# Fused Volterra convolution, convolutional self-attention cell and Hartley-domain mode mixing

A Trainium2 kernel in raw Bass, and a series of changes to it. Each change is traced through the code, then its result is given.

The kernel gives each engine its own hand-written program and orders the programs with counting semaphores. Queries and keys are split into two parts, written to `q_dram` and `k_dram`, and stacked from there by `stack_q` and `stack_k` into slots of `qst` and `kst`. All engines except the sync queue walk the same `plan`: max blocks go through the PSUM banks of `MAX_RING`, score tiles through `SCORE_RING`, and value products accumulate in the single bank of `O_RING`. The scalar engine writes exponentials into a ring of `PRING = 8` slots, which `expd` fills and `pv_done` frees. At each turn GpSimd copies the split maxima into rows of `qst` and counts them on `m_in`, which the first score of that half awaits.

## The inputs

The reference program's inputs, by name, type and shape:

~~~text
x: float32 [4, 32, 32, 32]
L0_conv_W1: float32 [288, 32]
L0_conv_W2: float32 [2592, 32]
L0_conv_bias_w: float32 [32, 1, 1]
L1_conv_weight: float32 [32, 32, 3, 3]
L1_conv_bias: float32 [32]
L2_conv_W_in: float32 [32, 32]
L2_conv_b_in: float32 [32]
L2_conv_Wq: float32 [4, 32, 32, 3, 3]
L2_conv_Wk: float32 [4, 32, 32, 3, 3]
L2_conv_Wv: float32 [4, 32, 32, 3, 3]
L2_conv_Wproj: float32 [4, 4, 32, 32]
L2_conv_b_gates: float32 [4, 32]
L2_conv_W_out: float32 [32, 32]
L2_conv_b_out: float32 [32]
L3_conv_weights1: float32 [32, 32, 32, 32]
~~~

## The kernel

This version passes the check below. Parts that the changes do not touch are left out, as marked.

~~~python
from contextlib import ExitStack
import numpy as np
import concourse.bass as bass
from concourse import mybir
F32 = mybir.dt.float32
BF16 = mybir.dt.bfloat16
I32 = mybir.dt.int32
F32R = mybir.dt.float32r
ACT = mybir.ActivationFunctionType
ALU = mybir.AluOpType
AX = mybir.AxisListType
P = 128
B, C, H, W = 4, 32, 32, 32
HW = H * W
HALF = HW // 2
WP = W + 2
NP = WP * WP
XPW = NP + 76
EPS = 1e-5
LINEAR = None
MAPS = [LINEAR, (0, 0), (0, 1), (1, 0), (1, 1), (1, -1), (2, 0), (0, 2), (1, 2), (1, -2), (2, 1), (2, -1), (2, 2), (2, -2)]
N_MAPS = len(MAPS)
PLANE = 386
TOP = 18 * WP
CUTS = ((0, TOP), (TOP, NP))
COL_TILES = 4
def tap_pair(d, py, px):
    dy, dx = d or (0, 0)
    qy, qx = py + dy, px + dx
    if not (0 <= qy <= 2 and 0 <= qx <= 2):
        return None
    return py * 3 + px, qy * 3 + qx
PAIRS = [(m, py, px) for m, d in enumerate(MAPS) for py in range(3) for px in range(3) if tap_pair(d, py, px)]
N_KEPT = 45
assert len(PAIRS) == 9 + N_KEPT
ROUNDS = [PAIRS[i:i + COL_TILES] for i in range(0, len(PAIRS), COL_TILES)]
VOLTERRA_SCALE = float(np.float32(1.0 / np.sqrt(N_KEPT)))
HEADS, HC = 4, 8
G = B * HEADS
KH = H - 2
KEYS = KH * KH
KHALF = KEYS // 2
DT = KEYS // P
KREST = KEYS - DT * P
KDIFF = KEYS
KW = KEYS + KHALF
K_RANGES = (slice(0, KHALF), slice(KDIFF, KW), slice(KHALF, KEYS))
PARTS = 2
HALF_TILES = HALF // P
SLOTS = G // 2
ROW_TILE = P // 2
STACK = PARTS * PARTS * HC
M_ROW = STACK + 1
MAX_ROWS = STACK + 1
S_ROWS = M_ROW + PARTS
ROWS_OF_MAX = HEADS * HALF_TILES
EXP_UNITS = HEADS * DT + 1
PRING = 8
GATES = (0, 2, 3)
SCORE_RING = (0, 1, 2)
MAX_RING = (3, 4, 5, 6)
O_RING = (7,)
XIN_BANKS = (0, 1, 2, 6, 3, 4, 5, 7)
PIECES = (slice(0, HALF), slice(HALF, HALF + HALF // 2), slice(HALF + HALF // 2, HW))
GATE_BANKS = ((3, 4, 5), (3, 4, 5), (0, 1, 2))
OUT_BANKS = (4, 7, 6)
MODES = 32
KG = MODES // 4
FIRST_AHEAD = 16
BLOCKS_PER_STEP = 4.5
STEP = 's0 X s1 X s2 X V s3 X'
REST_STEP = 's0 X V'
MOVED = 4
REPLICAS = [(what, j, n, engine) for j in range(2)
            for what, n, engine in (("k", 0, "act"), ("q", 0, "dve"), ("k", 1, "act"), ("k", 2, "dve"))]
ORDER_OF_MAX = [(2 * j + u) * HALF_TILES + qt for j in range(2) for qt in range(HALF_TILES) for u in range(2)]
WINDOW_AT = {(2, 5): "mean", (2, 9): "value", (2, 13): "gate"}
PAIRED = (0, 3, 6)
INTERLEAVE = True
MODE_STAGES = [(k2, lh) for k2 in range(2) for lh in range(2)]
POOL_MODES = 2
WM_PIECES = 4
WM_COLS = KG * MODES * C // WM_PIECES
def attention_plan():
    stream, i = [], 0
    def put(kind, *rest):
        nonlocal i
        stream.append((kind, i, *rest))
        i += 1
    for r in REPLICAS[:4]:
        put("replica", *r)
    group = []
    for s in range(2 * B):
        for p, a in enumerate(ORDER_OF_MAX):
            if s == 0 and p == 4:
                for r in REPLICAS[4:]:
                    put("replica", *r)
            kinds = ("diff", "first") if s < 1 or p % 8 in PAIRED else ("first", "second")
            group.append([("max", s, a, kind) for kind in kinds])
            if p % 2:
                for items in (zip(*group) if INTERLEAVE else group):
# ... lines 102 to 108 left out
    for at in [at for at, item in enumerate(stream) if item[0] == "turn"]:
        n = min(MOVED, len(stream) - 1 - at)
        moved = stream[at + 1:at + 1 + n] + [stream[at]]
        numbers = sorted(item[1] for item in moved)
        stream[at:at + 1 + n] = [(item[0], k, *item[2:]) for item, k in zip(moved, numbers)]
    plan = []
    def take(n):
        while n > 0 and stream:
            item = stream.pop(0)
            plan.append(item)
            if item[0] != "split":
                n -= 1
# ... lines 121 to 128 left out
    for s in range(2 * B):
        for t in range(DT + 1):
            pattern = (STEP if t < DT else REST_STEP).split()
            n0 = s * EXP_UNITS + t * HEADS
            due += BLOCKS_PER_STEP * (1.0 if t < DT else 0.6)
            taken = places = 0
            for what in pattern:
                if what[0] == "s":
                    plan.append(("score", n0 + int(what[1])))
                elif what[0] == "V":
                    if prev:
# ... lines 140 to 145 left out
            due -= taken
            if prev and prev[1] == DT:
                later += [(step, ("read", prev[0])), (step + 1, ("write", prev[0]))]
                if prev[0] == 2 * B - 2:
# ... lines 150 to 161 left out
CONSTS = {}
def _place(names):
    at = 0
    for name, n in names:
        CONSTS[name] = (at, n)
        at += n
    return at
N_FIRST = _place([("l0w", len(PAIRS) * 32), ("l0bias", 1)])
N_CONST = N_FIRST
# ... lines 171 to 177 left out
def build(nc, x, consts, wmodes, out):
    ctx = ExitStack()
    with ctx:
        def sb(name, shape, dt=F32):
            return ctx.enter_context(nc.sbuf_tensor(name, shape, dt))
        def sem(name):
            return ctx.enter_context(nc.semaphore(name))
# ... lines 185 to 192 left out
        base_a = nc.sbuf_base
        arena_a = sb("arena_a", [P, G * HALF + SLOTS * KW])
        base_b = nc.sbuf_base
        arena_b = sb("arena_b", [P, PRING * HALF + B * HW + KG * MODES * C])
        vt = sb("vt", [P, DT, G, 32])
        vrest = sb("vrest", [P, B, P])
# ... lines 199 to 210 left out
        zeros = sb("zeros", [P, 512], BF16)
        def c_(name, r0=0, r1=P):
            at, n = CONSTS[name]
            return cst[r0:r1, at:at + n]
        maps = arena_a[:, 0:N_MAPS * NP].rearrange("p (m n) -> p m n", n=NP)
        def over(base, name, words, shape):
            return nc.alloc_sbuf_tensor_at(name, [P] + shape, F32R, offset=base + 4 * words)[:]
        qst = over(base_a, "qst", 0, [2, SLOTS, HALF])
        kst = over(base_a, "kst", G * HALF, [SLOTS, KW])
        krest = over(base_c, "krest", 0, [SLOTS, P])
        mcols = over(base_c, "mcols", SLOTS * P + 3 * P, [P])
        mt_sb = over(base_c, "mt_sb", SLOTS * P + 4 * P, [P])[0:2 * ROWS_OF_MAX]
        assert SLOTS * P + 5 * P <= CONSTS["l0bias"][0]
        qst_f, kst_f, mt_f = (r.bitcast(F32) for r in (qst, kst, mt_sb))
        TMP = G * HALF
        l1s = cst[0:96, SLOTS * P:SLOTS * P + 3 * P].rearrange("p (s m) -> p s m", s=3)
        xm = arena_a[:, 0:8192].rearrange("p (n m) -> p n m", m=64)
        tmp3 = arena_a[:, TMP:TMP + 6 * HW].rearrange("p (t n) -> p t n", n=HW)
# ... lines 229 to 247 left out
        kparts_f, qparts_f = kparts.bitcast(F32), qparts.bitcast(F32)
        probs = arena_b[:, 0:PRING * HALF].rearrange("p (s n) -> p s n", n=HALF)
        attn = arena_b[:, PRING * HALF:PRING * HALF + B * HW].rearrange("p (b n) -> p b n", b=B)
        wm = arena_b[:, PRING * HALF + B * HW:]
        y1 = arena_b[:, 0:4 * HW]
        z1 = arena_b[:, 4 * HW:6 * HW]
        ps = ctx.enter_context(nc.psum_tensor("ps", [P, 8, 512], F32))
        def banks(i, n=2):
            return ps[:, i:i + n, :].rearrange("p a n -> p (a n)")
        q_dram = nc.dram_tensor("q_scratch", [PARTS, 2, HC, G, HALF], F32, kind="Internal").ap()
        k_dram = nc.dram_tensor("k_scratch", [PARTS, HC, G, KW], F32, kind="Internal").ap()
# ... lines 259 to 282 left out
        xin_dve = sem("xin_dve")
        xin_ready = sem("xin_ready")
        q_done = sem("q_done")
        k_done = sem("k_done")
# ... lines 287 to 304 left out
        fixed_ready = sem("fixed_ready")
        rest_zeroed = sem("rest_zeroed")
        rest_ready = sem("rest_ready")
        mcols_zeroed = sem("mcols_zeroed")
        rep_act = sem("rep_act")
        rep_dve = sem("rep_dve")
        max_scored = sem("max_scored")
        max_read = sem("max_read")
        max_relu = sem("max_relu")
        m_split = sem("m_split")
        m_in = sem("m_in")
        pattern_set = sem("pattern_set")
        pattern_in = sem("pattern_in")
        kd_written = sem("kd_written")
        qd_written = [sem("qd_written0"), sem("qd_written1")]
        k_in = [sem(f"k_in{i}") for i in range(1, 3)]
        q_in = [sem(f"q_in{i}") for i in range(1, 4)]
        scored = sem("scored")
        expd = sem("expd")
        pv_done = sem("pv_done")
        o_read = sem("o_read")
        o_summed = sem("o_summed")
        o_scaled = sem("o_scaled")
        attn_ready = sem("attn_ready")
        gate_done = sem("gate_done")
        gate_act = sem("gate_act")
        cell_ready = sem("cell_ready")
        cell_act = sem("cell_act")
        h_ready = sem("h_ready")
        wout_done = sem("wout_done")
        x3_ready = sem("x3_ready")
        xm_zeroed = sem("xm_zeroed")
# ... lines 337 to 354 left out
        def interior(ap):
            return ap[:, WP + 1:WP + 1 + 32 * WP].rearrange("p (y x) -> p y x", x=WP)[:, :, 0:W]
        def window(image, py, px, y0, ny, nx):
            rows = image[:, (y0 + py) * WP:(y0 + py + ny) * WP].rearrange("p (y x) -> p y x", x=WP)
            return rows[:, :, px:px + nx]
        plan = attention_plan()
        def block_bank(i):
            return MAX_RING[i % len(MAX_RING)]
# ... lines 363 to 369 left out
        for item in plan:
            if item[0] == "split":
                split_after[item[1]] = vector_reads
            elif item[0] in ("window", "turn") or (item[0] == "max" and item[4] != "diff"):
                vector_reads += 1
                blocks_read[item[1]] = (max_read, vector_reads)
# ... lines 376 to 389 left out
        partner = {}
        for (s, a, kind), i in block_of.items():
            if kind == "diff":
                partner[i] = block_of[s, a, "first"]
                partner[block_of[s, a, "first"]] = i
        first_kind = {}
        for item in plan:
            if item[0] == "max" and item[3] == 0:
                first_kind.setdefault(item[2], item[4])
        turn_of = {item[2]: item[1] for item in plan if item[0] == "turn"}
        def piece_bank(bank, p):
            return ps[:, bank, 0:PIECES[p].stop - PIECES[p].start]
        def first_of_pair(i):
            return partner[i]
        def mode_part(engine, k2, lh, g, part):
            rows = slice(32 * g, 32 * g + 32)
            half = slice(lh * MODES, (lh + 1) * MODES)
            dst = xm[rows].rearrange("p (jh k l) (jl m) -> p jh k (l jl) m", jh=2, k=2, jl=2)[
                :, :, k2, half, 8 * g + 4 * part:8 * g + 4 * part + 4]
            v = tmp3[rows, 4, :].rearrange("p (jh k n b) -> p jh k n b", jh=2, k=2, b=B)[:, :, k2, half]
            u = tmp3[rows, 3, :].rearrange("p (jh k n b) -> p jh k n b", jh=2, k=2, b=B)[:, :, k2, half]
            return engine.tensor_tensor(dst, v, u, ALU.subtract if part else ALU.add)
        def xin_bank(n):
            return ps[0:96, XIN_BANKS[n], :].rearrange("p (y x) -> p y x", x=W)
        def xin_slot(n):
            e, b = divmod(n, B)
            return xst[0:96, b, 16 * e * WP:16 * (e + 1) * WP].rearrange("p (y x) -> p y x", x=WP)[:, :, 1:1 + W]
        @block.sync
        def _(sp):
            for e in range(2):
                half = slice(e * HALF, (e + 1) * HALF)
                sp.dma_start(xa[:, half], x[:, half]).then_inc(x_loaded[e], 16)
            sp.dma_start(cst[:, 0:N_FIRST], consts[:, 0:N_FIRST]).then_inc(first_loaded, 16)
            sp.dma_start(cst[:, N_FIRST:N_CONST], consts[:, N_FIRST:N_CONST]).then_inc(consts_loaded, 16)
            sp.wait_ge(l0_half, 2)
            sp.wait_ge(pattern_set, 1)
            for u in range(2):
                r0 = ROW_TILE * u + STACK
                sp.dma_start(kst_f[r0:r0 + 1 + PARTS, 2:SLOTS, :],
                             pattern_f.unsqueeze(1).to_broadcast([1 + PARTS, SLOTS - 2, KW])
                             ).then_inc(pattern_in, 16)
            zero_words = HALF // 2
            for u in range(2):
                r0 = ROW_TILE * u + STACK
                sp.dma_start(qst_f.rearrange("p e s n -> p (e s n)")[r0:r0 + 32, 2 * HALF:].rearrange(
                    "p (a n) -> p a n", n=zero_words), zeros[r0:r0 + 32, :].bitcast(F32).unsqueeze(1).to_broadcast(
                        [32, (G - 2) * 2, zero_words])).then_inc(pattern_in, 16)
            def stack_k(i, s0, s1):
                for u in range(2):
                    for v in range(PARTS):
                        r0 = ROW_TILE * u + PARTS * HC * v
                        src = k_dram.rearrange("t c (s u) n -> u (t c) s n", u=2)[u][:, s0:s1]
                        sp.dma_start(kst_f[r0:r0 + PARTS * HC, s0:s1, :], src).then_inc(k_in[i], 16)
            def stack_q(i, e, s0, s1):
                for u in range(2):
                    for v in range(PARTS):
                        src = q_dram[v, e].rearrange("c (s u) n -> u c s n", u=2)[u][:, s0:s1]
                        for t in range(PARTS):
                            r0 = ROW_TILE * u + HC * (PARTS * v + t)
                            sp.dma_start(qst_f[r0:r0 + HC, e, s0:s1, :], src).then_inc(q_in[i], 16)
            sp.wait_ge(k_high, 3)
            sp.dma_start(k_dram[0].rearrange("c g n -> g c n"), kparts_f[:, 0, 0:KW]).then_inc(kd_written, 16)
            sp.wait_ge(k_low, 3)
            sp.dma_start(k_dram[1].rearrange("c g n -> g c n"), kparts_f[:, 1, 0:KW]).then_inc(kd_written, 16)
            for v, ready in enumerate((q_high, q_low)):
                sp.wait_ge(ready, 1)
                sp.dma_start(q_dram[v, 0].rearrange("c g n -> g c n"), qparts_f[:, v, 0:HALF]).then_inc(qd_written[0], 16)
            sp.wait_ge(kd_written, PARTS * 16)
            stack_k(0, 2, 4)
            sp.wait_ge(qd_written[0], PARTS * 16)
            stack_q(0, 0, 2, 4)
            for v, ready in enumerate((q_high, q_low)):
                sp.wait_ge(ready, 2)
                sp.dma_start(q_dram[v, 1].rearrange("c g n -> g c n"), qparts_f[:, v, HALF:HW]).then_inc(qd_written[1], 16)
            stack_k(1, 4, SLOTS)
            stack_q(1, 0, 4, SLOTS)
            sp.wait_ge(qd_written[1], PARTS * 16)
            sp.wait_ge(m_in, 2 * 16)
            stack_q(2, 1, 0, SLOTS)
            sp.wait_ge(pattern_in, 4 * 16)
            sp.wait_ge(max_scored, last_replica + 1)
            for k in range(WM_PIECES):
                cols = slice(k * WM_COLS, (k + 1) * WM_COLS)
                sp.wait_ge(m_in, 2 * 16 * (k + 1))
                sp.dma_start(wm[:, cols], wmodes[:, cols]).then_inc(wm_loaded, 16)
            for e in range(2):
                half = slice(e * HALF, (e + 1) * HALF)
                sp.wait_ge(res_ready, e + 1)
                sp.dma_start(out[:, half], xb[:, half]).then_inc(stored, 16)
            sp.wait_ge(stored, 2 * 16)
        @block.gpsimd
        def _(pool):
            nc.gpsimd.memset(zeros[:], 0.0).then_inc(zeros_ready, 1)
            nc.gpsimd.memset(minus_half[:], -0.5).then_inc(zeros_ready, 1)
# ... lines 484 to 487 left out
            def rsqrt(n):
                pool.wait_ge(var_ready, n + 1)
                nc.gpsimd.tensor_tensor(small[:, 3:4], small[:, 2:3], minus_half[:], ALU.pow).then_inc(rsqrt_done, 1)
                pool.wait_ge(rsqrt_done, n + 1)
# ... lines 492 to 497 left out
            for i in range(2):
                nc.gpsimd.tensor_copy(krest[:, i * SLOTS // 2:(i + 1) * SLOTS // 2].rearrange("p s m -> p (s m)"), zeros[:]
                                      ).then_inc(rest_zeroed, 1)
            pool.wait_ge(consts_loaded, 16)
            nc.gpsimd.tensor_copy(pattern_f, c_("mrows", 0, 1 + PARTS).to_broadcast([1 + PARTS, KW])
                                  ).then_inc(pattern_set, 1)
            rsqrt(1)
            pool.wait_ge(consts_loaded, 16)
            nc.gpsimd.tensor_copy(select[0:32].rearrange("p a j s m -> p (a j s m)"),
                                  cst[0:32, CONSTS["selk"][0]:CONSTS["ident"][0]]).then_inc(fixed_ready, 1)
            nc.gpsimd.tensor_copy(ident_r[:], c_("ident")).then_inc(fixed_ready, 1)
            nc.gpsimd.tensor_copy(mcols[:], zeros[:, 0:P]).then_inc(mcols_zeroed, 1)
            rsqrt(2)
            pool.wait_ge(xin_act, 2)
            pool.wait_ge(xin_dve, 2)
            nc.gpsimd.memset(xst[0:32, :, 0:WP], 0.0).then_inc(xin_ready, 1)
            pool.wait_ge(xin_act, 4)
            pool.wait_ge(xin_dve, 4)
            pool.wait_ge(xin_ready, 1)
            nc.gpsimd.memset(xst[64:96, :, (H - 1) * WP:H * WP], 0.0).then_inc(xin_ready, 1)
            pool.wait_ge(vt_ready, 2 + HEADS)
            pool.wait_ge(xin_ready, 2)
            nc.gpsimd.memset(vt[:, :, :, HC:HC + 1], 1.0).then_inc(vt_zeroed, 1)
            for h in range(HEADS):
                pool.wait_ge(vt_zeroed, 3 + h)
                nc.gpsimd.memset(vrest[32 * h:32 * h + KREST, :, 32 * h + HC:32 * h + HC + 1], 1.0
                                 ).then_inc(vt_zeroed, 1)
            pool.wait_ge(rest_zeroed, 2)
            pool.wait_ge(vt_zeroed, 3 + HEADS)
            rests = [0]
            def rest_tiles(b):
                for u in range(2):
                    r = slice(ROW_TILE * u, ROW_TILE * u + S_ROWS)
                    nc.gpsimd.tensor_tensor(
                        krest[r, 2 * b:2 * b + 2, :].rearrange("p s (h k) -> p s h k", h=HEADS)[:, :, :, 0:KREST],
                        kst[r, 2 * b:2 * b + 2, DT * P:KEYS].unsqueeze(2).to_broadcast([S_ROWS, 2, HEADS, KREST]),
                        c_("hmask", r.start, r.stop).rearrange("p (s h) -> p s h", s=2).unsqueeze(3).to_broadcast(
                            [S_ROWS, 2, HEADS, KREST]), ALU.mult).then_inc(rest_ready, 1)
                rests[0] += 2
                pool.wait_ge(rest_ready, rests[0])
            pool.wait_ge(rep_act, replicated[1][0])
            pool.wait_ge(rep_dve, replicated[1][1])
            rest_tiles(0)
            pool.wait_ge(pattern_in, 4 * 16)
            for item in plan:
                if item[0] == "turn":
                    s = item[2]
                    e, b = divmod(s, B)
                    pool.wait_ge(*blocks_read[item[1]])
                    for u in range(2):
                        r0 = ROW_TILE * u + M_ROW
                        n = PARTS * 2 * HALF_TILES
                        pool.dma_start(qst_f[r0:r0 + PARTS, e, 2 * b:2 * b + 2, :].rearrange("p s n -> p (s n)"),
                                       mt_f[n * u:n * (u + 1), :]).then_inc(m_in, 16)
                    if 1 <= s < B:
                        pool.wait_ge(k_in[min(s, 2) - 1], 4 * 16)
                        rest_tiles(s)
                elif item[0] == "read" and item[1] < 2 * B - 1:
                    n = item[1]
                    pool.wait_ge(o_summed, n + 1)
                    if n >= 2:
                        pool.wait_ge(attn_ready, n - 1)
                    nc.gpsimd.tensor_tensor(on[:, n % 2, :].rearrange("p (a c) -> p a c", c=32),
                                            ot[:, n % 2, :].rearrange("p (a c) -> p a c", c=32),
                                            rden[:, n % 2, :, None].to_broadcast([P, 16, 32]),
                                            ALU.mult).then_inc(o_scaled, 1)
            pool.wait_ge(scored, 2 * B * EXP_UNITS)
            nc.gpsimd.memset(arena_a[:, 0:8192], 0.0).then_inc(xm_zeroed, 1)
            rsqrt(3)
            pool.wait_ge(tu_ready, 8)
            pool.wait_ge(xm_zeroed, 1)
# ... lines 569 to 574 left out
        def _(act):
            act.wait_ge(padded, 1)
            for n0, n1 in CUTS:
                nc.scalar.activation(maps[:, 0, n0:n1], xp[:, n0:n1], ACT.Copy).then_inc(act_map, 1)
                nc.scalar.activation(maps[:, 1, n0:n1], xp[:, n0:n1], ACT.Square, scale=VOLTERRA_SCALE ** 0.5
                                     ).then_inc(act_map, 1)
            for e in range(2):
# ... lines 582 to 603 left out
            for item in plan:
                if item[0] == "score":
                    n = item[1]
                    act.wait_ge(scored, n + 1)
                    if n >= PRING:
                        old_half, old = divmod(n - PRING, EXP_UNITS)
                        act.wait_ge(pv_done, old_half * (DT + 1) + old // HEADS + 1)
                    nc.scalar.activation(probs[:, n % PRING, :], ps[:, SCORE_RING[n % len(SCORE_RING)], :], ACT.Exp).then_inc(expd, 1)
                elif item[0] == "max" and item[4] == "diff":
                    i = item[1]
                    d = diffs.index(i)
# ... lines 615 to 617 left out
                    nc.scalar.activation(relus[:, d % 3, :], ps[:, block_bank(i), 0:KHALF], ACT.Relu
                                         ).then_inc(max_relu, 1)
                elif item[0] == "replica" and item[5] == "act":
                    _, i, what, j, n, _ = item
                    act.wait_ge(max_scored, i + 1)
# ... lines 623 to 647 left out
        def _(dve):
            chain = [0]
            norms = [0]
            def link(ins):
                chain[0] += 1
                ins.then_inc(dve_step, 1)
                dve.wait_ge(dve_step, chain[0])
            def norm(src, dst):
                link(nc.vector.bn_stats(stats[:, 0:6], src[:, 0:HALF]))
                link(nc.vector.bn_stats(stats[:, 6:12], src[:, HALF:HW]))
                return norm_from_stats(src, dst)
            def norm_from_stats(src, dst):
                link(nc.vector.bn_aggr(small[:, 0:2], stats[:, :].rearrange("p (a b) -> p a b", b=6)))
                mean, var, v, y, t, nh = (small[:, i:i + 1] for i in range(6))
                nc.vector.tensor_scalar(nh, var, EPS, -0.5, ALU.add, ALU.mult).then_inc(dve_step, 1)
                chain[0] += 1
                nc.vector.tensor_scalar(v, var, EPS, None, ALU.add).then_inc(var_ready, 1)
                norms[0] += 1
                dve.wait_ge(rsqrt_done, norms[0])
                dve.wait_ge(dve_step, chain[0])
                link(nc.vector.scalar_tensor_tensor(t, y, nh, y, ALU.mult, ALU.mult))
                link(nc.vector.scalar_tensor_tensor(y, t, 1.5, y, ALU.add, ALU.mult))
                return nc.vector.tensor_scalar(dst, src3(src, dst), mean, y, ALU.subtract, ALU.mult)
            def src3(src, dst):
                return src.rearrange("p (y x) -> p y x", x=W) if len(dst.shape) == 3 else src
            for e in range(2):
                dve.wait_ge(x_loaded[e], 16)
# ... lines 675 to 677 left out
            dve.wait_ge(padded, 1)
            for n0, n1 in CUTS:
                for m, (dy, dx) in list(enumerate(MAPS))[2:]:
                    at = dy * WP + dx
                    nc.vector.scalar_tensor_tensor(maps[:, m, n0:n1], xp[:, n0:n1], VOLTERRA_SCALE,
                                                   xp[:, at + n0:at + n1], ALU.mult, ALU.mult).then_inc(map_ready, 1)
            for e in range(2):
                dve.wait_ge(l0_half, e + 1)
# ... lines 686 to 744 left out
            def split_max(s):
                dve.wait_ge(max_read, split_after[s])
                link(nc.vector.tensor_reduce(negm[:], mx[:], AX.X, ALU.max, negate=True))
                if s > 0:
                    dve.wait_ge(max_scored, turn_of[s - 1] + 1)
                else:
                    dve.wait_ge(mcols_zeroed, 1)
                of_m = mcols[:, 0:2 * ROWS_OF_MAX].rearrange("p (u v j t) -> p v j u t", u=2, v=PARTS, j=2)
                high, low = of_m[:, 0], of_m[:, 1]
                whole = negm[:].rearrange("p (j u t) -> p j u t", j=2, u=2)
                link(nc.vector.tensor_copy(high, whole))
                nc.vector.tensor_tensor(low, whole, high, ALU.subtract).then_inc(m_split, 1)
            dve.wait_ge(l1_read, 4)
            for item in plan:
# ... lines 759 to 783 left out
                elif item[0] == "turn":
                    _, i, s = item
                    dve.wait_ge(max_scored, i + 1)
                    if s > 0:
                        dve.wait_ge(m_in, 2 * 16 * s)
                    nc.vector.tensor_copy(mt_sb[:], ps[0:2 * ROWS_OF_MAX, block_bank(i), 0:P]).then_inc(max_read, 1)
                elif item[0] == "window":
# ... lines 791 to 876 left out
            for i in range(2):
                src = banks(4 + 2 * i).rearrange("p (b c k jl) -> p b k jl c", b=B, c=C, jl=2)
                dst = tmp3[:, 3 + i, :].rearrange("p (k l jl b) -> p b k jl l", b=B, l=MODES, jl=2)
                for b in range(B):
                    if b % 2 == 0:
                        dve.wait_ge(cols_done, 2 * i + b // 2 + 1)
                    nc.vector.transpose(dst[:, b], src[:, b]).then_inc(tu_ready, 1)
            dve.wait_ge(tu_ready, 8)
            dve.wait_ge(xm_zeroed, 1)
# ... lines 886 to 911 left out
        def _(pe):
            mm = nc.tensor.matmul
            def keep_clock(bank, n):
                for _ in range(n):
                    mm(ps[:, bank, :], zeros[:, 0:P], zeros[:], start=True, stop=True)
# ... lines 917 to 971 left out
            for n in range(2 * B):
# ... lines 973 to 977 left out
                last.then_inc(xin_done, 1)
            def conv_tap(banks_of, weights, rows, cols, first, signal, e, px):
                ny = rows // 2
                for b in range(B):
                    last = mm(ps[32 * b:32 * b + 32, banks_of[e], 0:ny * cols].rearrange("p (y x) -> p y x", x=cols),
                              weights[:, px, :], window(xst[:, b, :], first, first + px, ny * e, ny, cols),
                              start=(px == 0), stop=(px == 2))
                if px == 2:
                    last.then_inc(signal, 1)
# ... lines 987 to 990 left out
            for e in range(2):
                pe.wait_ge(xin_ready, e + 1)
                for px in range(3):
                    conv_tap((0, 1), qkv[:, 1], KH, KH, 1, k_done, e, px)
            for px in range(3):
                conv_tap((2, 7), qkv[:, 0], H, W, 0, q_done, 0, px)
            def ring_bank(i):
                if i >= len(MAX_RING):
                    pe.wait_ge(*blocks_read[i - len(MAX_RING)])
                return block_bank(i)
            def replica(i, what, j, n):
                bank = ring_bank(i)
                r = images[0]
                if what == "k":
                    pe.wait_ge(k_low, n + 1)
                    for u in range(PARTS):
                        last = mm(ps[:, bank, 0:KHALF], select[r, 0, j, u], kparts[r, u, K_RANGES[n]],
                                  start=(u == 0), stop=(u == 1))
                else:
                    pe.wait_ge(q_low, n + 1)
                    for v in range(PARTS):
                        last = mm(ps[:, bank, :], select[r, 1, j, v], qparts[r, v, n * HALF:(n + 1) * HALF],
                                  start=(v == 0), stop=(v == 1))
                last.then_inc(max_scored, 1)
            def of_window(i, what):
# ... lines 1016 to 1029 left out
                last.then_inc(max_scored, 1)
            def turn_values(part):
                if part == 0:
                    pe.wait_ge(vs_ready, 1)
                    pe.wait_ge(q_low, 2)
# ... lines 1035 to 1042 left out
                last.then_inc(vt_done, 1)
            def max_block(i, s, a, kind):
                bank = ring_bank(i)
                e, b = divmod(s, B)
                h, qt = divmod(a, HALF_TILES)
                j, u = divmod(h, 2)
                r = slice(ROW_TILE * u, ROW_TILE * u + MAX_ROWS)
                at = {"first": 0, "second": KHALF, "diff": KDIFF}[kind]
                mm(ps[:, bank, 0:KHALF], qst[r, e, 2 * b + j, qt * P:(qt + 1) * P], kst[r, 2 * b + j, at:at + KHALF],
                   start=True, stop=True).then_inc(max_scored, 1)
            def turn_maxima(i, s):
                bank = ring_bank(i)
                pe.wait_ge(m_split, s + 1)
                mm(ps[:, bank, 0:P], mcols[:], ident_r[:], start=True, stop=True).then_inc(max_scored, 1)
            def score_tile(n):
# ... lines 1058 to 1062 left out
                if i == 0:
                    pe.wait_ge(m_in, 2 * 16 * (half + 1))
                if i < HEADS * DT:
                    t, h = divmod(i, HEADS)
                    j, u = divmod(h, 2)
                    r = slice(ROW_TILE * u, ROW_TILE * u + S_ROWS)
                    last = mm(ps[:, bank, :], kst[r, 2 * b + j, t * P:(t + 1) * P], qst[r, e, 2 * b + j, :],
                              start=True, stop=True)
                else:
                    if half < B:
                        pe.wait_ge(rest_ready, 2 * (b + 1))
                    for j in range(2):
                        last = mm(ps[:, bank, :], krest[:, 2 * b + j, :], qst[:, e, 2 * b + j, :],
                                  start=(j == 0), stop=(j == 1))
                last.then_inc(scored, 1)
            def values(half, t, part):
                cols = {"": slice(0, HALF), "0": slice(0, HALF // 2), "1": slice(HALF // 2, HALF)}[part]
                n0 = half * EXP_UNITS + t * HEADS
                bank = O_RING[half % len(O_RING)]
                if t == 0 and half >= len(O_RING):
                    pe.wait_ge(o_read, half - len(O_RING) + 1)
                if t < DT:
                    pe.wait_ge(expd, n0 + HEADS)
                    for h in range(HEADS):
                        last = mm(ps[32 * h:32 * h + 32, bank, cols], vt[:, t, half % B * HEADS + h, :],
                                  probs[:, (n0 + h) % PRING, cols], start=(t == 0), stop=False,
                                  skip_group_check=True)
                else:
                    pe.wait_ge(expd, n0 + 1)
                    last = mm(ps[:, bank, cols], vrest[:, half % B, :], probs[:, n0 % PRING, cols], start=False,
                              stop=True, skip_group_check=True)
                if part != "0":
                    last.then_inc(pv_done, 1)
            proj = c_("proj").rearrange("p (s o) -> p s o", o=32)
            windows = {item[2]: item[1] for item in plan if item[0] == "window"}
            pe.wait_ge(fixed_ready, 2)
            for item in plan:
                if item[0] == "max":
                    _, _, s, a, kind = item
                    if s == 0 and a % (2 * HALF_TILES) == 0 and kind == "diff":
                        for what, n in (("q", 0), ("k", 0), ("k", 1)):
                            pe.wait_ge(*copied[a // (2 * HALF_TILES), what, n])
                    elif s in (1, 2) and a == 0 and kind == first_kind[s]:
                        pe.wait_ge(pattern_in, 4 * 16)
                        pe.wait_ge(k_in[s - 1], 4 * 16)
                        pe.wait_ge(q_in[s - 1], 8 * 16)
                    elif s == B and a == 0 and kind == first_kind[s]:
                        pe.wait_ge(q_in[2], 8 * 16)
                    max_block(*item[1:])
                elif item[0] == "replica":
                    replica(*item[1:5])
                elif item[0] == "window":
                    of_window(*item[1:])
                elif item[0] == "conv":
                    _, what, e, px = item
                    if what == "q":
                        conv_tap((2, 7), qkv[:, 0], H, W, 0, q_done, e, px)
                    else:
                        if (e, px) == (0, 0):
                            pe.wait_ge(k_low, 3)
                        conv_tap((0, 1), qkv[:, 2], KH, KH, 1, v_done, e, px)
                elif item[0] == "vt":
                    turn_values(item[1])
# ... lines 1126 to 1166 left out
            for i, m in enumerate(("mt", "mrt")):
                pe.wait_ge(t2_ready, i + 1)
                src = tmp3[:, 1 + i, :].rearrange("p (c k) -> p c k", k=MODES)
                for b in range(B):
                    for g in range(4):
                        dst = ps[32 * g:32 * g + 32, 4 + 2 * i + b // 2, (b % 2) * 256:(b % 2 + 1) * 256]
                        last = mm(dst.rearrange("p (c k) -> p c k", k=KG), c_(m)[:, 32 * b:32 * b + 32],
                                  src[:, :, KG * g:KG * (g + 1)], start=True, stop=True)
                    if b % 2:
                        last.then_inc(cols_done, 1)
# ... lines 1177 to 1210 left out
def transform_matrix(n):
    if n == 1:
        return np.ones((1, 1), np.float32)
    m = transform_matrix(n // 2)
    k = np.arange(n // 2)
    cas = (np.cos(2 * np.pi * k / n) + np.sin(2 * np.pi * k / n)).astype(np.float32)[:, None]
    even = np.zeros((n // 2, n), np.float32)
    even[:, 0::2] = m
    odd = np.zeros((n // 2, n), np.float32)
    odd[:, 1::2] = m
    return np.concatenate([even + cas * odd, even - cas * odd], axis=0)
def blocks(m):
    out = np.zeros((P, P), np.float32)
    for b in range(B):
        out[32 * b:32 * b + 32, 32 * b:32 * b + 32] = m
    return out
def layout_consts(i):
    c = np.zeros((P, N_CONST), np.float32)
    def put(name, value, rows=P):
        at, n = CONSTS[name]
        c[0:rows, at:at + n] = np.asarray(value).reshape(rows, n)
# ... lines 1232 to 1237 left out
    put("l0w", np.tile(l0, (B, 1, 1)))
    put("l0bias", np.tile(np.asarray(i["L0_conv_bias_w"]).reshape(32), B))
# ... lines 1240 to 1248 left out
    put("l1bias", np.tile(np.asarray(i["L1_conv_bias"]), B))
    put("win", blocks(np.asarray(i["L2_conv_W_in"]).T))
    put("bin", np.tile(np.asarray(i["L2_conv_b_in"]), B))
    qkv = np.stack([np.asarray(i["L2_conv_" + n])[0] for n in ("Wq", "Wk", "Wv")])
    put("qkv", qkv.transpose(3, 2, 0, 4, 1), 96)
    put("v2w", np.tile(np.asarray(i["L2_conv_Wv"])[2].reshape(32, C, 9).transpose(1, 2, 0), (B, 1, 1)))
    wproj = np.asarray(i["L2_conv_Wproj"])[list(GATES)]
    proj = np.zeros((HEADS, 32, 3, 32), np.float32)
    proj[:, 0:HC] = wproj[:, 0].reshape(3, 32, HEADS, HC).transpose(2, 3, 0, 1)
    put("proj", proj)
    put("proj2", np.tile(wproj[:, 2].transpose(2, 0, 1), (B, 1, 1)))
    put("gbias", np.tile(np.asarray(i["L2_conv_b_gates"])[list(GATES)].T, (B, 1)))
    put("wout", blocks(np.asarray(i["L2_conv_W_out"]).T))
    put("bout", np.tile(np.asarray(i["L2_conv_b_out"]), B))
# ... lines 1263 to 1283 left out
    put("jsum", np.tile(np.eye(32, dtype=np.float32), (4, 1)))
# ... lines 1285 to 1293 left out
def kernel(**inputs):
# ... lines 1295 to 1301 left out
    args = [nc.dram_tensor(n, a.shape, F32, kind="ExternalInput").ap() for n, a in arrays.items()]
    out = nc.dram_tensor("out", [P, HW], F32, kind="ExternalOutput").ap()
# ... lines 1304 to 1307 left out
~~~

## The check

Each version is built for the chip and then run in the instruction-level simulator with its race detector on. The run must end, and the outputs must be finite and agree with the reference within bounds. A version can fail by a data race (a PSUM bank conflict among them), a semaphore race, a deadlock, NaN or inf, wrong values, a read of memory that it has not written, or a refusal by the build. The simulator fills memory that was never written with NaN and refuses most reads of bytes that still belong to an earlier tile.

## Change 1, to the kernel above

~~~diff
--- before.py
+++ after.py
@@ -317,8 +317,8 @@
         pattern_in = sem("pattern_in")
         kd_written = sem("kd_written")
         qd_written = [sem("qd_written0"), sem("qd_written1")]
-        k_in = [sem(f"k_in{i}") for i in range(1, 3)]
-        q_in = [sem(f"q_in{i}") for i in range(1, 4)]
+        k_in = [sem(f"k_in{i}") for i in range(1, B)]
+        q_in = [sem(f"q_in{i}") for i in range(1, B + 1)]
         scored = sem("scored")
         expd = sem("expd")
         pv_done = sem("pv_done")
@@ -456,8 +456,6 @@
                 sp.dma_start(q_dram[v, 0].rearrange("c g n -> g c n"), qparts_f[:, v, 0:HALF]).then_inc(qd_written[0], 16)
             sp.wait_ge(kd_written, PARTS * 16)
             stack_k(0, 2, 4)
-            sp.wait_ge(qd_written[0], PARTS * 16)
-            stack_q(0, 0, 2, 4)
             for v, ready in enumerate((q_high, q_low)):
                 sp.wait_ge(ready, 2)
                 sp.dma_start(q_dram[v, 1].rearrange("c g n -> g c n"), qparts_f[:, v, HALF:HW]).then_inc(qd_written[1], 16)
@@ -515,8 +513,18 @@
             pool.wait_ge(xin_dve, 4)
             pool.wait_ge(xin_ready, 1)
             nc.gpsimd.memset(xst[64:96, :, (H - 1) * WP:H * WP], 0.0).then_inc(xin_ready, 1)
+            def stack_q(i, e, s0, s1):
+                for u in range(2):
+                    for v in range(PARTS):
+                        src = q_dram[v, e].rearrange("c (s u) n -> u c s n", u=2)[u][:, s0:s1]
+                        for t in range(PARTS):
+                            r0 = ROW_TILE * u + HC * (PARTS * v + t)
+                            pool.dma_start(qst_f[r0:r0 + HC, e, s0:s1, :], src).then_inc(q_in[i], 16)
+            pool.wait_ge(xin_ready, 2)
+            pool.wait_ge(qd_written[0], PARTS * 16)
+            stack_q(0, 0, 2, 4)
+            stack_q(1, 0, 4, 6)
             pool.wait_ge(vt_ready, 2 + HEADS)
-            pool.wait_ge(xin_ready, 2)
             nc.gpsimd.memset(vt[:, :, :, HC:HC + 1], 1.0).then_inc(vt_zeroed, 1)
             for h in range(HEADS):
                 pool.wait_ge(vt_zeroed, 3 + h)
@@ -549,8 +557,13 @@
                         n = PARTS * 2 * HALF_TILES
                         pool.dma_start(qst_f[r0:r0 + PARTS, e, 2 * b:2 * b + 2, :].rearrange("p s n -> p (s n)"),
                                        mt_f[n * u:n * (u + 1), :]).then_inc(m_in, 16)
+                    if s == 0:
+                        pool.wait_ge(m_in, 2 * 16)
+                        stack_q(2, 0, 6, SLOTS)
+                        pool.wait_ge(qd_written[1], PARTS * 16)
+                        stack_q(3, 1, 0, SLOTS)
                     if 1 <= s < B:
-                        pool.wait_ge(k_in[min(s, 2) - 1], 4 * 16)
+                        pool.wait_ge(k_in[s - 1], 4 * 16)
                         rest_tiles(s)
                 elif item[0] == "read" and item[1] < 2 * B - 1:
                     n = item[1]
@@ -1085,7 +1098,7 @@
                     pe.wait_ge(expd, n0 + HEADS)
                     for h in range(HEADS):
                         last = mm(ps[32 * h:32 * h + 32, bank, cols], vt[:, t, half % B * HEADS + h, :],
-                                  probs[:, (n0 + h) % PRING, cols], start=(t == 0), stop=False,
+                                  probs[:, (n0 + h) % PRING, cols], start=(t == 0 and part != "1"), stop=False,
                                   skip_group_check=True)
                 else:
                     pe.wait_ge(expd, n0 + 1)
~~~

The change lengthens `k_in` and `q_in`, issues several `stack_q` transfers from the GpSimd queue, drops the sync queue's `stack_q(0, 0, 2, 4)` with its wait, and edits `rest_tiles` waits and `start`. Two things are to be checked: whether every `k_in[s - 1]` awaited before `rest_tiles(s)` reaches `4 * 16`, and whether `8 * 16` on each awaited `q_in` means the `qst` slots read next have landed.

`stack_k` issues 2 x `PARTS` = 4 transfers of 16, so one call raises its semaphore to 64. The sync queue calls only `stack_k(0, 2, 4)` and `stack_k(1, 4, SLOTS)`. GpSimd awaits `k_in[0]`, `k_in[1]` and, at `s == 3`, `k_in[2]`, which no line raises. That wait can never end, but it stands at the fourth turn of the plan.

`q_in[0]` has GpSimd's eight transfers. `q_in[1]` has two sets, GpSimd's `stack_q(1, 0, 4, 6)` and the sync queue's `stack_q(1, 0, 4, SLOTS)`, so 128 shows neither set complete.

The sync set is at fault earlier, in its source. It reads `q_dram[v, 0]`, whose two writes raise `qd_written[0]` to 32. The deleted line was the sync queue's only wait on that semaphore, and GpSimd's wait holds GpSimd alone. Only `kd_written`, `q_high` and `q_low` are awaited in between. One queue starts descriptors in order, yet a later read may pass an unfinished write. The read of `q_scratch` is unordered as soon as it is issued: a data race.

Verdict: it fails with a data race.

Result: the version failed with a data race.

~~~text
RaceCondition: Single-core race (core 0)
READ(q_scratch) without proper synchronization with prior op WRITE(q_scratch) that updates qd_written0 to 16, but this READ only waited on qd_written0 >= 0. Both are SDMA packets (numbered per (queue, engine) ring, over the whole run, in the order their producers registered them): prior is packets on HWDGE queue of SP (qSPDynamicHW) engines 0,1,2,3,4,5,6,7,8,9,10,11,12,13,14,15 (#10 on engine 0); current is packets on HWDGE queue of SP (qSPDynamicHW) engines 0,1,2,3,4,5,6,7 (#22 on engine 0): the two DMAs spray these bytes over their engines differently (or the simulator does not know which en [cut]
[cut]
~~~

## Change 2, to the kernel above

~~~diff
--- before.py
+++ after.py
@@ -68,7 +68,7 @@
 KG = MODES // 4
 FIRST_AHEAD = 16
 BLOCKS_PER_STEP = 4.5
-STEP = 's0 X s1 X s2 X V s3 X'
+STEP = 's0 X s1 X s2 X V0 s3 X V1'
 REST_STEP = 's0 X V'
 MOVED = 4
 REPLICAS = [(what, j, n, engine) for j in range(2)
@@ -1085,7 +1085,7 @@
                     pe.wait_ge(expd, n0 + HEADS)
                     for h in range(HEADS):
                         last = mm(ps[32 * h:32 * h + 32, bank, cols], vt[:, t, half % B * HEADS + h, :],
-                                  probs[:, (n0 + h) % PRING, cols], start=(t == 0), stop=False,
+                                  probs[:, (n0 + h) % PRING, cols], start=(t == 0 and part != "1"), stop=False,
                                   skip_group_check=True)
                 else:
                     pe.wait_ge(expd, n0 + 1)
~~~

The change splits the value product of each full step into column halves `V0` and `V1`, and withholds `start` from the second half. Two things are to be checked: whether the `V1` matmuls at `t == 0` find the written-bits of their columns in the `O_RING` bank clear, and whether `pv_done` rises once per step, after both halves have read their `probs` slots.

`STEP` places `V0`, then `s3` and `X`, then `V1`; `values` gives them columns 0 to 256 and 256 to 512 of bank 7. At `t == 0` the four `V0` matmuls, one per head, write partitions `32 * h` to `32 * h + 32` with `start=True`. The Trainium skill's page "PSUM — Partial Sum Buffer" says that such a matmul clears the written-bits of the whole bank over the quadrants it writes, then sets those of its own columns. The heads cover all four quadrants. Scores use banks 0 to 2 and max blocks banks 3 to 6, so `V1` finds its columns clear and overwrites them, while the bits of `V0` stay set. From `t == 1` both halves add.

`pv_done` rises under `part != "0"`: once per split step, on the last `V1` matmul, and once for a whole `V`. Matmuls complete in program order, so `V0` has read its slots by then. The scalar engine's wait still counts `DT + 1` = 8 rises per half before a `probs` slot is reused.

Verdict: it passes the check.

Result: the version passed the check.

## Change 3, to the kernel above

This one passes the check and is taken as given; a later change starts from it.

~~~diff
--- before.py
+++ after.py
@@ -317,8 +317,8 @@
         pattern_in = sem("pattern_in")
         kd_written = sem("kd_written")
         qd_written = [sem("qd_written0"), sem("qd_written1")]
-        k_in = [sem(f"k_in{i}") for i in range(1, 3)]
-        q_in = [sem(f"q_in{i}") for i in range(1, 4)]
+        k_in = [sem(f"k_in{i}") for i in range(1, B)]
+        q_in = [sem(f"q_in{i}") for i in range(1, B + 1)]
         scored = sem("scored")
         expd = sem("expd")
         pv_done = sem("pv_done")
~~~

## Change 4, on top of change 2

~~~diff
--- before.py
+++ after.py
@@ -515,8 +515,18 @@
             pool.wait_ge(xin_dve, 4)
             pool.wait_ge(xin_ready, 1)
             nc.gpsimd.memset(xst[64:96, :, (H - 1) * WP:H * WP], 0.0).then_inc(xin_ready, 1)
+            def stack_q(i, e, s0, s1):
+                for u in range(2):
+                    for v in range(PARTS):
+                        src = q_dram[v, e].rearrange("c (s u) n -> u c s n", u=2)[u][:, s0:s1]
+                        for t in range(PARTS):
+                            r0 = ROW_TILE * u + HC * (PARTS * v + t)
+                            pool.dma_start(qst_f[r0:r0 + HC, e, s0:s1, :], src).then_inc(q_in[i], 16)
+            pool.wait_ge(xin_ready, 2)
+            pool.wait_ge(qd_written[0], PARTS * 16)
+            stack_q(0, 0, 2, 4)
+            stack_q(1, 0, 4, 6)
             pool.wait_ge(vt_ready, 2 + HEADS)
-            pool.wait_ge(xin_ready, 2)
             nc.gpsimd.memset(vt[:, :, :, HC:HC + 1], 1.0).then_inc(vt_zeroed, 1)
             for h in range(HEADS):
                 pool.wait_ge(vt_zeroed, 3 + h)
~~~

The change adds a `stack_q` to the GpSimd block, which issues slots 2 to 5 of the first `qst` half after `qd_written[0]`, and moves the `xin_ready` wait earlier. Two things are to be checked: whether each region of `qst_f` is written by one queue only before it is read, and whether `8 * 16` on `q_in[0]` and `q_in[1]` means that all awaited slots have landed.

GpSimd's `stack_q(0, 0, 2, 4)` writes slots 2 and 3 of the first `qst` half. The version it starts from keeps the sync queue's `stack_q(0, 0, 2, 4)`, with the same source, rows and slots. Each side waits for `qd_written[0]` to reach 32, which puts both after the writes of `q_dram` and neither after the other. The Trainium skill's page "DMA: Bandwidth & Descriptors" gives only the awaited completion semaphore as an order between transfers, and the sync queue awaits no `q_in`. When it issues its set, after `stack_k(0, 2, 4)`, nothing shows that GpSimd's writes of the same bytes have landed.

The counts are unsound as well. `q_in[0]` and `q_in[1]` each receive 16 transfers, 256, against a wait for 128. On `q_in[1]` eight of them cover slots 4 and 5 only, while `s == 3` reads slots 6 and 7 with no further wait.

Those counts matter first at the tensor engine's max blocks of `s` 1 to 3. The double write of `qst` is met when the second set is issued: a data race.

Verdict: it fails with a data race.

Result: the version failed with a data race.

~~~text
RaceCondition: Single-core race (core 0)
WRITE(qst_49) without proper synchronization with prior op WRITE(qst_49) that updates q_in1 to 16, but this WRITE only waited on q_in1 >= 0. Both are SDMA packets (numbered per (queue, engine) ring, over the whole run, in the order their producers registered them): prior is packets on SWDGE queue 0 (qPoolDynamic) engines 0,1,2,3,4,5,6,7 (#0 on engine 0); current is packets on HWDGE queue of SP (qSPDynamicHW) engines 0,1,2,3,4,5,6,7 (#16 on engine 0): different DMA queues, and nothing but a waited semaphore orders packets across queues. Remedy: wait the earlier DMA's semaphore before issuing th [cut]
[cut]
~~~

## Change 5, on top of change 3

~~~diff
--- before.py
+++ after.py
@@ -440,13 +440,6 @@
                         r0 = ROW_TILE * u + PARTS * HC * v
                         src = k_dram.rearrange("t c (s u) n -> u (t c) s n", u=2)[u][:, s0:s1]
                         sp.dma_start(kst_f[r0:r0 + PARTS * HC, s0:s1, :], src).then_inc(k_in[i], 16)
-            def stack_q(i, e, s0, s1):
-                for u in range(2):
-                    for v in range(PARTS):
-                        src = q_dram[v, e].rearrange("c (s u) n -> u c s n", u=2)[u][:, s0:s1]
-                        for t in range(PARTS):
-                            r0 = ROW_TILE * u + HC * (PARTS * v + t)
-                            sp.dma_start(qst_f[r0:r0 + HC, e, s0:s1, :], src).then_inc(q_in[i], 16)
             sp.wait_ge(k_high, 3)
             sp.dma_start(k_dram[0].rearrange("c g n -> g c n"), kparts_f[:, 0, 0:KW]).then_inc(kd_written, 16)
             sp.wait_ge(k_low, 3)
@@ -456,16 +449,13 @@
                 sp.dma_start(q_dram[v, 0].rearrange("c g n -> g c n"), qparts_f[:, v, 0:HALF]).then_inc(qd_written[0], 16)
             sp.wait_ge(kd_written, PARTS * 16)
             stack_k(0, 2, 4)
-            sp.wait_ge(qd_written[0], PARTS * 16)
-            stack_q(0, 0, 2, 4)
             for v, ready in enumerate((q_high, q_low)):
                 sp.wait_ge(ready, 2)
                 sp.dma_start(q_dram[v, 1].rearrange("c g n -> g c n"), qparts_f[:, v, HALF:HW]).then_inc(qd_written[1], 16)
-            stack_k(1, 4, SLOTS)
-            stack_q(1, 0, 4, SLOTS)
-            sp.wait_ge(qd_written[1], PARTS * 16)
-            sp.wait_ge(m_in, 2 * 16)
-            stack_q(2, 1, 0, SLOTS)
+            for b in range(2, B):
+                if b > 2:
+                    sp.wait_ge(m_in, 2 * 16)
+                stack_k(b - 1, 2 * b, 2 * b + 2)
             sp.wait_ge(pattern_in, 4 * 16)
             sp.wait_ge(max_scored, last_replica + 1)
             for k in range(WM_PIECES):
@@ -515,8 +505,18 @@
             pool.wait_ge(xin_dve, 4)
             pool.wait_ge(xin_ready, 1)
             nc.gpsimd.memset(xst[64:96, :, (H - 1) * WP:H * WP], 0.0).then_inc(xin_ready, 1)
+            def stack_q(i, e, s0, s1):
+                for u in range(2):
+                    for v in range(PARTS):
+                        src = q_dram[v, e].rearrange("c (s u) n -> u c s n", u=2)[u][:, s0:s1]
+                        for t in range(PARTS):
+                            r0 = ROW_TILE * u + HC * (PARTS * v + t)
+                            pool.dma_start(qst_f[r0:r0 + HC, e, s0:s1, :], src).then_inc(q_in[i], 16)
+            pool.wait_ge(xin_ready, 2)
+            pool.wait_ge(qd_written[0], PARTS * 16)
+            stack_q(0, 0, 2, 4)
+            stack_q(1, 0, 4, 6)
             pool.wait_ge(vt_ready, 2 + HEADS)
-            pool.wait_ge(xin_ready, 2)
             nc.gpsimd.memset(vt[:, :, :, HC:HC + 1], 1.0).then_inc(vt_zeroed, 1)
             for h in range(HEADS):
                 pool.wait_ge(vt_zeroed, 3 + h)
@@ -549,8 +549,13 @@
                         n = PARTS * 2 * HALF_TILES
                         pool.dma_start(qst_f[r0:r0 + PARTS, e, 2 * b:2 * b + 2, :].rearrange("p s n -> p (s n)"),
                                        mt_f[n * u:n * (u + 1), :]).then_inc(m_in, 16)
+                    if s == 0:
+                        pool.wait_ge(m_in, 2 * 16)
+                        stack_q(2, 0, 6, SLOTS)
+                        pool.wait_ge(qd_written[1], PARTS * 16)
+                        stack_q(3, 1, 0, SLOTS)
                     if 1 <= s < B:
-                        pool.wait_ge(k_in[min(s, 2) - 1], 4 * 16)
+                        pool.wait_ge(k_in[s - 1], 4 * 16)
                         rest_tiles(s)
                 elif item[0] == "read" and item[1] < 2 * B - 1:
                     n = item[1]
@@ -1085,7 +1090,7 @@
                     pe.wait_ge(expd, n0 + HEADS)
                     for h in range(HEADS):
                         last = mm(ps[32 * h:32 * h + 32, bank, cols], vt[:, t, half % B * HEADS + h, :],
-                                  probs[:, (n0 + h) % PRING, cols], start=(t == 0), stop=False,
+                                  probs[:, (n0 + h) % PRING, cols], start=(t == 0 and part != "1"), stop=False,
                                   skip_group_check=True)
                 else:
                     pe.wait_ge(expd, n0 + 1)
@@ -1102,12 +1107,12 @@
                     if s == 0 and a % (2 * HALF_TILES) == 0 and kind == "diff":
                         for what, n in (("q", 0), ("k", 0), ("k", 1)):
                             pe.wait_ge(*copied[a // (2 * HALF_TILES), what, n])
-                    elif s in (1, 2) and a == 0 and kind == first_kind[s]:
+                    elif 1 <= s < B and a == 0 and kind == first_kind[s]:
                         pe.wait_ge(pattern_in, 4 * 16)
                         pe.wait_ge(k_in[s - 1], 4 * 16)
                         pe.wait_ge(q_in[s - 1], 8 * 16)
                     elif s == B and a == 0 and kind == first_kind[s]:
-                        pe.wait_ge(q_in[2], 8 * 16)
+                        pe.wait_ge(q_in[B - 1], 8 * 16)
                     max_block(*item[1:])
                 elif item[0] == "replica":
                     replica(*item[1:5])
~~~

The change moves all `stack_q` transfers to the GpSimd queue, divides the `qst` and `kst` loads by batch, and adapts the waits and the `start` flag. Two things are to be checked: whether each awaited `k_in` and `q_in` count covers the slots that `max_block` and `rest_tiles` then read, and whether GpSimd's waits on `qd_written` and `m_in` can be met without work that waits on GpSimd.

Each `stack_k` call raises 4 x 16 = 64 and each `stack_q` call 8 x 16 = 128. The sync queue loads `kst` slots 2-3, 4-5 and 6-7 under `k_in[0]` to `k_in[2]`. GpSimd loads the same slots of the first `qst` half under `q_in[0]` to `q_in[2]`, and the whole second half under `q_in[3]`. For `s` from 1 to 3, `max_block` and `rest_tiles(s)` read slots 2s and 2s + 1 behind index `s - 1`; `s == B` reads the second half behind `q_in[B - 1]`. One call feeds each semaphore, so a full count leaves nothing in flight.

GpSimd's wait for 32 on `m_in` is met by its own two transfers just above. The sync queue issues both `qd_written` pairs ahead of its own `m_in` wait, and the `pattern_set` and `xin_ready` that this work needs were raised earlier by GpSimd. The tensor engine awaits the `stack_k` and `stack_q` transfers behind these waits first at `s == 3`; of GpSimd's counts the score tiles of half 0 need `vt_zeroed` 7, `m_in` 32 and `rest_ready` 2, already supplied. `STEP` holds whole `V` items, so `start` keeps its value.

Verdict: it passes the check.

Result: the version passed the check.

## Change 6, on top of change 5

~~~diff
--- before.py
+++ after.py
@@ -1112,7 +1112,7 @@
                         pe.wait_ge(k_in[s - 1], 4 * 16)
                         pe.wait_ge(q_in[s - 1], 8 * 16)
                     elif s == B and a == 0 and kind == first_kind[s]:
-                        pe.wait_ge(q_in[B - 1], 8 * 16)
+                        pe.wait_ge(q_in[2], 8 * 16)
                     max_block(*item[1:])
                 elif item[0] == "replica":
                     replica(*item[1:5])
~~~

The change makes the tensor engine wait on `q_in[2]` instead of `q_in[B - 1]` before the first `max_block` with `s == B`. Two things are to be checked: whether the awaited semaphore counts the transfers that fill the second half of `qst`, and whether some other wait orders `stack_q(3, 1, 0, SLOTS)` before the tensor engine's reads of that half.

`q_in[2]` counts `stack_q(2, 0, 6, SLOTS)`, slots 6 and 7 of the first half, and the tensor engine has already awaited it at `s == 3`. The second half is filled by `stack_q(3, 1, 0, SLOTS)` under `q_in[3]`, which no line now awaits.

GpSimd issues that set at turn 0 and, on the same queue at turn 1, two transfers on `m_in`. The Trainium skill's page "DMA: Bandwidth & Descriptors" says that all 16 engines post an increment for a GpSimd transfer, and that each lands only after every earlier write of its engine. So `m_in` at 64 means that the second half has landed. Turn 2 cannot supply that count early: GpSimd issues its transfers after the vector engine's turn copy, which first waits for `2 * 16 * s` = 64.

That copy raises `max_read`, and `ring_bank` holds the block four numbers later until it has. The stream takes `s` in rising order and sets a turn back by `MOVED = 4` items, so blocks of `s == 3` come between, and every read with `s == B` follows the copy.

Verdict: it passes the check.

Result: the version passed the check.
